# A change to a kernel

A Trainium2 kernel in raw Bass for eight cores. Each change is traced through the code before it is run; then its result is given, and at the end why.

## The inputs

From the reference program:

~~~python
kernel_name = 'mk_recurrent_d1_jaxref_1024_746985'
def setup_inputs(seed: int = 0):
    np.random.seed(seed)
    _w = jnp.asarray
    def _L0_attn_setup():
        import jax, jax.numpy as jnp
        import numpy as np
        N, B, C = (288, 64, 1024)
        H = 16
        P_PER_TASK = 4
        NUM_TASKS = 7
        def _prompt_mask(n, p, num_tasks, dtype):
            P = (num_tasks + 1) * p
            r = jnp.arange(n)[:, None]
            c = jnp.arange(n)[None, :]
            blocked = (c < P) & ~((r < P) & (r >= c // p * p))
            return jnp.where(blocked, -jnp.inf, 0.0).astype(dtype)
        key = jax.random.key(seed)
        k1, k2, k3 = jax.random.split(key, 3)
        x = jax.random.normal(k1, (N, B, C), dtype=jnp.float32)
        Wqkv = jax.random.normal(k2, (3 * C, C), dtype=jnp.float32) * 0.02
        bqkv = jnp.zeros((3 * C,), dtype=jnp.float32)
        Wproj = jax.random.normal(k3, (C, C), dtype=jnp.float32) * 0.02
        bproj = jnp.zeros((C,), dtype=jnp.float32)
        return {'x': x, 'Wqkv': Wqkv, 'bqkv': bqkv, 'Wproj': Wproj, 'bproj': bproj}
    _L0_attn_in = _L0_attn_setup()
    def _L0_ffn_setup():
        import jax, jax.numpy as jnp
        import numpy as np
        B, S, D_IN, D_OUT, N_COMP = (4, 2048, 1024, 1024, 8)
        key = jax.random.key(seed)
        kx, ksw, kcw = jax.random.split(key, 3)
        sel_lim = (6.0 / (D_IN + D_OUT * N_COMP)) ** 0.5
        comp_lim = (6.0 / (D_OUT + D_IN)) ** 0.5
        return {'x': jax.random.normal(kx, (B, S, D_IN), dtype=jnp.float32), 'sel_w': jax.random.uniform(ksw, (D_OUT * N_COMP, D_IN), minval=-sel_lim, maxval=sel_lim, dtype=jnp.float32), 'sel_b': jnp.zeros((D_OUT * N_COMP,), dtype=jnp.float32), 'comp_w': jax.random.uniform(kcw, (N_COMP, D_OUT, D_IN), minval=-comp_lim, maxval=comp_lim, dtype=jnp.float32), 'comp_b': jnp.zeros((N_COMP, D_OUT), dtype=jnp.float32)}
    _L0_ffn_in = _L0_ffn_setup()
    _d = {
        "L0_attn_x": _L0_attn_in["x"],
        "L0_attn_Wqkv": _L0_attn_in["Wqkv"],
        "L0_attn_bqkv": _L0_attn_in["bqkv"],
        "L0_attn_Wproj": _L0_attn_in["Wproj"],
        "L0_attn_bproj": _L0_attn_in["bproj"],
        "L0_ffn_sel_w": _L0_ffn_in["sel_w"],
        "L0_ffn_sel_b": _L0_ffn_in["sel_b"],
        "L0_ffn_comp_w": _L0_ffn_in["comp_w"],
        "L0_ffn_comp_b": _L0_ffn_in["comp_b"],
    }
    _x0 = _d["L0_attn_x"]
    _d["L0_attn_x"] = jax.random.normal(jax.random.fold_in(jax.random.key(seed), 1), (4, 4096, 1024), dtype=_x0.dtype)
    del _x0
    return _d
~~~

## The kernel

This version passes the check below.

~~~python
import numpy as np
from contextlib import ExitStack
import concourse.bass as bass
import concourse.mybir as mybir
from concourse.bass_utils import run_bass_kernel_spmd
F32 = mybir.dt.float32
BF16 = mybir.dt.bfloat16
U16 = mybir.dt.uint16
AF = mybir.ActivationFunctionType
ALU = mybir.AluOpType
AX = mybir.AxisListType
NCORES = 8
NSEQ = 4
IBC = 512
NT = 16
CM = 1024
KC = 8
NC = 8
HD = 64
SCALE = float(HD) ** -0.5
NCOMP = 8
NXT = 7
NRING = 8
NQKV = 96
NH = 128
NPIECE = 24 + 2 * 64 + 8
def half_of(h):
    return h // 16, (h // 2) % 8, h % 2
def cmp_steps(h):
    oc, w, half = half_of(h)
    return oc * 14 + (w - 1) * 2 + half + 1
def av_unit(h):
    j = (h - 6) // 3
    return j if h >= 6 and h % 3 == 0 and j < 32 else None
def proj_after(h):
    if h == NH - 1:
        return [5, 6, 7]
    return [(h - 107) // 4] if h >= 107 and (h - 107) % 4 == 0 else []
def group_order():
    groups = []
    for h in range(NH):
        groups += [("s", h), ("c", h)]
        for oc in proj_after(h):
            groups += [("p", 2 * oc), ("p", 2 * oc + 1)]
    return groups
def piece_order():
    pieces = [("q", i) for i in range(24)]
    for kind, at in group_order():
        if at % 2 == 0:
            pieces.append((kind, at // 2))
    return pieces
GROUPS = group_order()
PIECES = piece_order()
GROUP_AT = {g: i for i, g in enumerate(GROUPS)}
PIECE_AT = {g: i for i, g in enumerate(PIECES)}
def gate_at(h):
    g = h - 18
    if g < 0 or g % 16 > 1:
        return None
    return g // 16, g % 16
def qkv_unit(c, comp, tb):
    if c < 2:
        return tb * 6 + c * 3 + comp
    return 24 + (c - 2) * 12 + comp * 4 + tb
def build_program():
    nc = bass.Bass("TRN2", target_bir_lowering=False)
    x_h = nc.dram_tensor("x", [NSEQ, IBC, CM], F32, kind="ExternalInput").ap()
    w_h = nc.dram_tensor("w", [NPIECE, 128, 1024], F32, kind="ExternalInput").ap()
    xf_h = nc.dram_tensor("xf", [NC, 128, 2048], F32, kind="ExternalInput").ap()
    bt_h = nc.dram_tensor("btab", [128, 160], F32, kind="ExternalInput").ap()
    aw_h = nc.dram_tensor("awgt", [2, 2, 16, NSEQ, IBC], BF16, kind="Internal").ap()
    out_h = nc.dram_tensor("out", [NC, 128, 2048], F32, kind="ExternalOutput").ap()
    es0 = ExitStack()
    es_q = ExitStack()
    es_g = ExitStack()
    es_x = ExitStack()
    es_r = ExitStack()
    def sb(es, name, shape, dt):
        return es.enter_context(nc.sbuf_tensor(name, shape, dt))
    xnT = sb(es0, "xnT", [128, KC, 2048], BF16)
    ring = sb(es0, "ring", [128, NRING, KC, 128], BF16)
    Mx = sb(es0, "Mx", [128, 2, 1024], F32)
    Cb = sb(es0, "Cb", [128, 2, 1024], BF16)
    mask = sb(es0, "mask", [128, 2, 1024], U16)
    Aw = sb(es0, "Aw", [128, 1024], BF16)
    smd = sb(es0, "smd", [128, 1024], F32)
    smm = sb(es0, "smm", [128, 256], F32)
    smz = sb(es0, "smz", [128, 256], F32)
    smr = sb(es0, "smr", [128, 256], F32)
    abuf = sb(es0, "abuf", [128, 2, 2048], BF16)
    P2 = sb(es0, "P2", [128, 2048], BF16)
    T1 = sb(es0, "T1", [128, 1024], F32)
    ident = sb(es0, "ident", [128, 128], BF16)
    Zr = sb(es0, "Zr", [128, 62], BF16)
    bt = sb(es0, "bt", [128, 160], F32)
    eps_t = sb(es0, "eps_t", [128, 1], F32)
    bn6 = sb(es0, "bn6", [128, 2, 12], F32)
    mv = sb(es0, "mv", [128, NT, 2], F32)
    std = sb(es0, "std", [128, NT], F32)
    rstd = sb(es0, "rstd", [128, NT], F32)
    nmr = sb(es0, "nmr", [128, NT], F32)
    vA = sb(es0, "vA", [128, NC + 1, 2048], BF16)
    vT = vA[:, 1:NC + 1, :]
    attnT = vA[:, 0:NC, :]
    qk = sb(es_q, "qk", [128, 3, 2, 2048], BF16)
    prod = sb(es_q, "prod", [128, 2, 2048], BF16)
    es_q.close()
    Fg = sb(es_g, "Fg", [128, NC, 2, 1024], BF16)
    xt = sb(es_x, "xt", [128, NXT, CM], F32)
    xnb = sb(es_x, "xnb", [128, 2, CM], BF16)
    es_x.close()
    xre = sb(es_r, "xre", [128, 8, 1024], F32)
    es_r.close()
    es_g.close()
    outs = abuf[:].rearrange("p a f -> p (a f)").bitcast(F32).rearrange("p (a f) -> p a f", a=2)
    psum = [es0.enter_context(nc.psum_tensor(f"slot{i}", [128, 1024], F32)) for i in range(3)]
    aux = es0.enter_context(nc.psum_tensor("aux", [128, 1024], F32))
    def qkv_bank(u):
        return psum[(u % 6) // 2][:, (u % 2) * 512:(u % 2) * 512 + 512]
    def slot(kind, at):
        return psum[GROUP_AT[kind, at] % 3]
    def aux_bank(i):
        return aux[:, (i % 2) * 512:(i % 2) * 512 + 512]
    def sem(name):
        return es0.enter_context(nc.semaphore(name))
    const_ok = sem("const_ok")
    aw_out = sem("aw_out")
    ab_in = [sem("ab_in0"), sem("ab_in1")]
    bt_in = sem("bt_in")
    x_in = [sem(f"x_in{i}") for i in range(NXT)]
    stat_ok = sem("stat_ok")
    var_ok = sem("var_ok")
    std_ok = sem("std_ok")
    rsq_ok = sem("rsq_ok")
    rs_ok = sem("rs_ok")
    xn_ok = sem("xn_ok")
    tr_pe = sem("tr_pe")
    tr_out = sem("tr_out")
    w_in = [sem(f"w_in{i}") for i in range(NRING)]
    qkv_pe = sem("qkv_pe")
    qkv_out = sem("qkv_out")
    prod_ok = sem("prod_ok")
    sc_pe = sem("sc_pe")
    sm_step = sem("sm_step")
    dif_ok = sem("dif_ok")
    exp_ok = sem("exp_ok")
    a_ok = sem("a_ok")
    s_pe = sem("s_pe")
    c_pe = sem("c_pe")
    s0_out = sem("s0_out")
    c_out = sem("c_out")
    mask_ok = sem("mask_ok")
    max_ok = sem("max_ok")
    cp_ok = sem("cp_ok")
    p2_ok = sem("p2_ok")
    t1_ok = sem("t1_ok")
    av_ok = sem("av_ok")
    xr_in = [sem(f"xr_in{i}") for i in range(8)]
    fg_ok = sem("fg_ok")
    proj_pe = sem("proj_pe")
    gate_ok = sem("gate_ok")
    out_ok = sem("out_ok")
    o_done = [sem("o_done0"), sem("o_done1")]
    def rows_of(t):
        return t // 4, slice((t % 4) * 128, (t % 4) * 128 + 128)
    def sync_program(e):
        for t in range(NT):
            nn, rows = rows_of(t)
            if t >= NXT:
                e.wait_ge(xn_ok, t - NXT + 1)
            e.dma_start(out=xt[:, t % NXT, :], in_=x_h[nn, rows, :]).then_inc(x_in[t % NXT], 16)
            if t == 3:
                e.dma_start(out=bt[:], in_=bt_h).then_inc(bt_in, 16)
        e.wait_ge(tr_pe, NT)
        for p in range(8):
            load_rows(e, p)
        e.wait_ge(a_ok, 1)
        for bq in range(4):
            for n2 in range(2):
                e.dma_start(out=aw_h[n2, :, :, :, bq * 128:bq * 128 + 128].rearrange("a h m b -> (a h) m b"),
                            in_=Aw[bq * 32:bq * 32 + 32, n2 * 512:n2 * 512 + 512].rearrange("p (m b) -> p m b", m=NSEQ)
                            ).then_inc(aw_out, 16)
        e.wait_ge(aw_out, 128)
        for j in range(32):
            c, n = j // 4, j % 4
            if j >= 2:
                e.wait_ge(p2_ok, j - 1)
            for hh in range(2):
                e.dma_start(out=abuf[hh * 64:hh * 64 + 64, j % 2, :],
                            in_=aw_h[n // 2, n % 2, 2 * c + hh].rearrange("m b -> (m b)").unsqueeze(0).broadcast_to(
                                (64, 2048))).then_inc(ab_in[j % 2], 16)
        for p in range(14):
            store_rows(e, p)
            if p < 8:
                load_rows(e, p + 8)
        store_rows(e, 14)
        store_rows(e, 15)
        e.wait_ge(o_done[0], 16 * 8)
        e.wait_ge(o_done[1], 16 * 8)
    def load_rows(e, p):
        e.dma_start(out=xre[:, p % 8, :],
                    in_=xf_h[p // 2, :, (p % 2) * 1024:(p % 2) * 1024 + 1024]).then_inc(xr_in[p % 8], 16)
    def store_rows(e, p):
        e.wait_ge(out_ok, p + 1)
        e.dma_start(out=out_h[p // 2, :, (p % 2) * 1024:(p % 2) * 1024 + 1024],
                    in_=outs[:, p % 2, :]).then_inc(o_done[p % 2], 16)
    def tensor_program(e):
        def weight(i):
            return ring[:, i % NRING]
        def weight_wait(i):
            e.wait_ge(w_in[i % NRING], 16 * (i // NRING + 1))
        def tile_transposes(t):
            e.wait_ge(xn_ok, t + 1)
            if t >= 2:
                e.wait_ge(tr_out, t - 1)
            bank = aux_bank(t).bitcast(BF16)
            for k in range(KC):
                tr = e.transpose(bank[:, k * 128:(k + 1) * 128], xnb[:, t % 2, k * 128:(k + 1) * 128], ident[:])
            tr.then_inc(tr_pe, 1)
        def qkv_matmuls(c, comp, tb):
            u, i = qkv_unit(c, comp, tb), c * 3 + comp
            if u >= 6:
                e.wait_ge(qkv_out, u - 5)
            for k in range(KC):
                mm = e.matmul(qkv_bank(u), weight(i)[:, k, :], xnT[:, k, tb * 512:(tb + 1) * 512],
                              start=(k == 0), stop=(k == KC - 1))
            mm.then_inc(qkv_pe, 1)
        def score_matmuls(j):
            c, n = j // 4, j % 4
            e.wait_ge(prod_ok, j + 1)
            pj = prod[:, j % 2, :].rearrange("p (m b) -> p m b", m=NSEQ)
            row = (n % 2) * 16 + 2 * c
            for bq in range(4):
                mm = e.matmul(aux[bq * 32:bq * 32 + 32, (n // 2) * 512:(n // 2) * 512 + 512],
                              Zr[:, 30 - row:62 - row], pj[:, :, bq * 128:bq * 128 + 128],
                              start=(c == 0 and n % 2 == 0), stop=(c == NC - 1 and n % 2 == 1))
            mm.then_inc(sc_pe, 1)
        def slot_wait(kind, at):
            g = GROUP_AT[kind, at] - 3
            if g < 0:
                return
            kind, at = GROUPS[g]
            if kind == "c":
                e.wait_ge(c_out, at + 1)
            elif kind == "p":
                e.wait_ge(gate_ok, at + 1)
            elif half_of(at)[1] == 0:
                e.wait_ge(s0_out, half_of(at)[0] * 2 + at % 2 + 1)
            else:
                e.wait_ge(max_ok, cmp_steps(at))
        def half_matmuls(kind, at, rows):
            i = PIECE_AT[kind, at // 2]
            if at % 2 == 0:
                weight_wait(i)
            slot_wait(kind, at)
            ps = slot(kind, at)
            for q in range(2):
                tok = (at % 2) * 1024 + q * 512
                for k in range(KC):
                    mm = e.matmul(ps[:, q * 512:(q + 1) * 512], weight(i)[:, k, :], rows[:, k, tok:tok + 512],
                                  start=(k == 0), stop=(k == KC - 1))
            return mm
        e.wait_ge(const_ok, 6)
        for t in range(4):
            tile_transposes(t)
        for tb in range(4):
            e.wait_ge(tr_out, 4 * tb + 4)
            for i in range(6):
                if tb == 0:
                    weight_wait(i)
                qkv_matmuls(i // 3, i % 3, tb)
                if tb < 3 and i in (1, 2, 4, 5):
                    tile_transposes(4 * tb + 4 + (1, 2, 4, 5).index(i))
        for c in range(2, NC):
            for comp in range(3):
                weight_wait(c * 3 + comp)
                for tb in range(4):
                    qkv_matmuls(c, comp, tb)
                    at = comp * 4 + tb
                    if c == 2 and at % 3 == 2:
                        score_matmuls(2 * (at // 3))
                        score_matmuls(2 * (at // 3) + 1)
                    elif at % 3 == 2:
                        score_matmuls((c - 1) * 4 + at // 3)
        e.wait_ge(qkv_out, NQKV)
        for h in range(NH):
            half_matmuls("s", h, xnT).then_inc(s_pe, 1)
            if h == 0:
                score_matmuls(28)
                score_matmuls(29)
            half_matmuls("c", h, xnT).then_inc(c_pe, 1)
            if h == 0:
                score_matmuls(30)
                score_matmuls(31)
            for oc in proj_after(h):
                if oc == 0:
                    e.wait_ge(av_ok, 32)
                for half in range(2):
                    half_matmuls("p", 2 * oc + half, attnT).then_inc(proj_pe, 1)
    def scalar_program(e):
        def square_root(t):
            e.wait_ge(var_ok, t + 1)
            e.activation(std[:, t:t + 1], mv[:, t, 1:2], AF.Sqrt, bias=eps_t[:]).then_inc(std_ok, 1)
        def normalize(t):
            e.wait_ge(rs_ok, t + 1)
            if t >= 2:
                e.wait_ge(tr_pe, t - 1)
            e.activation(xnb[:, t % 2, :], xt[:, t % NXT, :], AF.Identity, scale=rstd[:, t:t + 1],
                         bias=nmr[:, t:t + 1]).then_inc(xn_ok, 1)
        def qkv_evict(c, comp, tb):
            u = qkv_unit(c, comp, tb)
            e.wait_ge(qkv_pe, u + 1)
            if comp < 2 and c >= 3:
                e.wait_ge(prod_ok, (c - 2) * 4)
            dst = vT[:, c, tb * 512:(tb + 1) * 512] if comp == 2 else qk[:, c % 3, comp, tb * 512:(tb + 1) * 512]
            e.activation(dst, qkv_bank(u), AF.Identity, bias=bt[:, c * 3 + comp:c * 3 + comp + 1]).then_inc(qkv_out, 1)
        def ffn_evict(h):
            oc, w, half = half_of(h)
            if w == 0:
                e.wait_ge(s_pe, h + 1)
                if oc:
                    e.wait_ge(max_ok, cmp_steps(h - 2))
                col = 24 + oc * 8
                e.activation(Mx[:, half, :], slot("s", h)[:], AF.Identity,
                             bias=bt[:, col:col + 1]).then_inc(s0_out, 1)
                dst = Fg[:, oc, half, :]
            else:
                if cmp_steps(h) > 2:
                    e.wait_ge(cp_ok, cmp_steps(h) - 2)
                dst = Cb[:, cmp_steps(h) % 2, :]
            e.wait_ge(c_pe, h + 1)
            col = 88 + oc * 8 + w
            e.activation(dst, slot("c", h)[:], AF.Identity, bias=bt[:, col:col + 1]).then_inc(c_out, 1)
        def gate(oc, half):
            e.wait_ge(cp_ok, oc * 14 + 12 + half + 1)
            e.activation(Fg[:, oc, half, :], Fg[:, oc, half, :], AF.Silu).then_inc(fg_ok, 1)
        e.wait_ge(const_ok, 6)
        square_root(0)
        for t in range(4):
            square_root(t + 1)
            normalize(t)
        e.wait_ge(bt_in, 16)
        for tb in range(4):
            for i in range(6):
                if tb < 3 and i in (0, 1, 3, 4):
                    t = 4 * tb + 4 + (0, 1, 3, 4).index(i)
                    if t + 1 < NT:
                        square_root(t + 1)
                    normalize(t)
                qkv_evict(i // 3, i % 3, tb)
        for c in range(2, NC):
            for comp in range(3):
                for tb in range(4):
                    qkv_evict(c, comp, tb)
        for h in range(NH):
            ffn_evict(h)
            if h == 1:
                e.wait_ge(dif_ok, 1)
                e.activation(smd[:], smd[:], AF.Exp, scale=SCALE).then_inc(exp_ok, 1)
            if gate_at(h):
                gate(*gate_at(h))
        gate(7, 0)
        gate(7, 1)
    def vector_program(e):
        def statistics(t):
            b = bn6[:, t % 2, :]
            e.wait_ge(x_in[t % NXT], 16 * (t // NXT + 1))
            if t >= 2:
                e.wait_ge(var_ok, t - 1)
            e.bn_stats(b[:, 0:6], xt[:, t % NXT, 0:512]).then_inc(stat_ok, 1)
            e.bn_stats(b[:, 6:12], xt[:, t % NXT, 512:1024]).then_inc(stat_ok, 1)
            e.wait_ge(stat_ok, 2 * t + 2)
            e.bn_aggr(mv[:, t, :], b).then_inc(var_ok, 1)
        def inverse_root(t):
            e.wait_ge(std_ok, t + 1)
            e.reciprocal(rstd[:, t:t + 1], std[:, t:t + 1]).then_inc(rsq_ok, 1)
            e.wait_ge(rsq_ok, t + 1)
            e.scalar_tensor_tensor(out=nmr[:, t:t + 1], in0=mv[:, t, 0:1], scalar=-1.0, in1=rstd[:, t:t + 1],
                                   op0=ALU.mult, op1=ALU.mult).then_inc(rs_ok, 1)
        def tile_evict(t):
            e.wait_ge(tr_pe, t + 1)
            e.tensor_copy(out=xnT[:, :, t * 128:(t + 1) * 128],
                          in_=aux_bank(t).bitcast(BF16).rearrange("p (k b) -> p k b", k=KC)).then_inc(tr_out, 1)
        def products(j):
            c, n = j // 4, j % 4
            e.wait_ge(qkv_out, qkv_unit(c, 1, 3) + 1)
            if j >= 2:
                e.wait_ge(sc_pe, j - 1)
            q_n = qk[:, c % 3, 0, n * 512:(n + 1) * 512].unsqueeze(1).broadcast_to((128, NSEQ, 512))
            e.tensor_tensor(out=prod[:, j % 2, :].rearrange("p (m b) -> p m b", m=NSEQ),
                            in0=qk[:, c % 3, 1, :].rearrange("p (m b) -> p m b", m=NSEQ),
                            in1=q_n, op=ALU.mult).then_inc(prod_ok, 1)
        def by_m(tile):
            return tile[:].rearrange("p (a m b) -> p a m b", a=2, m=NSEQ)
        def by_b(tile):
            return tile[:].rearrange("p (a m b) -> p a b m", a=2, m=NSEQ)
        def over_m(tile):
            return tile[:].rearrange("p (a b) -> p a b", a=2).unsqueeze(2).broadcast_to((128, 2, NSEQ, 128))
        def softmax_head():
            e.wait_ge(sc_pe, 32)
            e.tensor_reduce(out=smm[:], in_=by_b(aux), axis=AX.X, op=ALU.max).then_inc(sm_step, 1)
            e.wait_ge(sm_step, 1)
            e.tensor_tensor(out=by_m(smd), in0=by_m(aux), in1=over_m(smm), op=ALU.subtract).then_inc(dif_ok, 1)
        def softmax_tail():
            e.wait_ge(exp_ok, 1)
            e.tensor_reduce(out=smz[:], in_=by_b(smd), axis=AX.X, op=ALU.add).then_inc(sm_step, 1)
            e.wait_ge(sm_step, 2)
            e.reciprocal(smr[:], smz[:]).then_inc(sm_step, 1)
            e.wait_ge(sm_step, 3)
            e.tensor_tensor(out=by_m(Aw), in0=by_m(smd), in1=over_m(smr), op=ALU.mult).then_inc(a_ok, 1)
        def compare(h):
            oc, w, half = half_of(h)
            n = cmp_steps(h)
            ps = slot("s", h)
            col = 24 + oc * 8 + w
            e.wait_ge(s_pe, h + 1)
            if w == 1:
                e.wait_ge(s0_out, oc * 2 + half + 1)
            else:
                e.wait_ge(max_ok, n - 2)
            if n > 2:
                e.wait_ge(cp_ok, n - 2)
            e.scalar_tensor_tensor(out=mask[:, n % 2, :], in0=ps[:], scalar=bt[:, col:col + 1], in1=Mx[:, half, :],
                                   op0=ALU.add, op1=ALU.is_gt).then_inc(mask_ok, 1)
            e.wait_ge(mask_ok, n)
            e.scalar_tensor_tensor(out=Mx[:, half, :], in0=ps[:], scalar=bt[:, col:col + 1], in1=Mx[:, half, :],
                                   op0=ALU.add, op1=ALU.max).then_inc(max_ok, 1)
        def choose(h):
            oc, w, half = half_of(h)
            n = cmp_steps(h)
            e.wait_ge(c_out, h + 1)
            e.wait_ge(mask_ok, n)
            if n > 2:
                e.wait_ge(cp_ok, n - 2)
            e.copy_predicated(out=Fg[:, oc, half, :], mask=mask[:, n % 2, :],
                              data=Cb[:, n % 2, :]).then_inc(cp_ok, 1)
        def weigh_values(j):
            c, n = j // 4, j % 4
            e.wait_ge(ab_in[j % 2], 32 * (j // 2 + 1))
            if j:
                e.wait_ge(t1_ok, j)
            e.tensor_tensor(out=P2[:], in0=abuf[:, j % 2, :], in1=vT[:, c, :], op=ALU.mult).then_inc(p2_ok, 1)
            e.wait_ge(p2_ok, j + 1)
            if j:
                e.wait_ge(av_ok, j)
            e.tensor_tensor(out=T1[:], in0=P2[:, 0:1024], in1=P2[:, 1024:2048], op=ALU.add).then_inc(t1_ok, 1)
            e.wait_ge(t1_ok, j + 1)
            e.tensor_tensor(out=attnT[:, c, n * 512:(n + 1) * 512], in0=T1[:, 0:512], in1=T1[:, 512:1024],
                            op=ALU.add).then_inc(av_ok, 1)
        def epilogue(p):
            oc, half = p // 2, p % 2
            if p >= 2:
                e.wait_ge(o_done[p % 2], 16 * (p // 2))
            e.wait_ge(proj_pe, p + 1)
            e.wait_ge(fg_ok, p + 1)
            e.scalar_tensor_tensor(out=outs[:, p % 2, :], in0=slot("p", p)[:], scalar=bt[:, 152 + oc:153 + oc],
                                   in1=Fg[:, oc, half, :], op0=ALU.add, op1=ALU.mult).then_inc(gate_ok, 1)
            e.wait_ge(gate_ok, p + 1)
            e.wait_ge(xr_in[p % 8], 16 * (p // 8 + 1))
            e.tensor_tensor(out=outs[:, p % 2, :], in0=outs[:, p % 2, :], in1=xre[:, p % 8, :],
                            op=ALU.add).then_inc(out_ok, 1)
        for step in range(NT + 3):
            if step < NT:
                statistics(step)
            if 1 <= step <= NT:
                inverse_root(step - 1)
            if step >= 3:
                tile_evict(step - 3)
        e.wait_ge(bt_in, 16)
        for j in range(32):
            products(j)
        softmax_head()
        softmax_tail()
        for h in range(NH):
            oc, w, half = half_of(h)
            if w:
                compare(h)
            if av_unit(h) is not None:
                weigh_values(av_unit(h))
            if w:
                choose(h)
            for oc in proj_after(h):
                epilogue(2 * oc)
                epilogue(2 * oc + 1)
    def gpsimd_program(e):
        e.memset(eps_t[:], 1e-5).then_inc(const_ok, 1)
        e.memset(ident[:], 0.0).then_inc(const_ok, 1)
        e.memset(Zr[:], 0.0).then_inc(const_ok, 1)
        e.wait_ge(const_ok, 3)
        e.affine_select(out=ident[:], in_=ident[:], compare_op=ALU.not_equal, fill=1.0, base=0,
                        pattern=[[-1, 128]], channel_multiplier=1).then_inc(const_ok, 1)
        e.wait_ge(const_ok, 4)
        e.memset(Zr[0:64, 30:31], 1.0).then_inc(const_ok, 1)
        e.wait_ge(const_ok, 5)
        e.memset(Zr[64:128, 31:32], 1.0).then_inc(const_ok, 1)
        e.wait_ge(x_in[2], 16)
        for i in range(NPIECE):
            if i >= NRING:
                j = i - NRING
                if j < 24:
                    e.wait_ge(qkv_pe, qkv_unit(j // 3, j % 3, 3) + 1)
                else:
                    kind, at = PIECES[j]
                    e.wait_ge({"s": s_pe, "c": c_pe, "p": proj_pe}[kind], 2 * at + 2)
            e.dma_start(out=ring[:, i % NRING].rearrange("p k o -> p (k o)"),
                        in_=w_h[i]).then_inc(w_in[i % NRING], 16)
    with nc.Block() as block:
        block.sync(sync_program)
        block.tensor(tensor_program)
        block.scalar(scalar_program)
        block.vector(vector_program)
        block.gpsimd(gpsimd_program)
    es0.close()
    return nc
def _prep_inputs(L0_attn_x, L0_attn_Wqkv, L0_attn_bqkv, L0_attn_Wproj,
                 L0_attn_bproj, L0_ffn_sel_w, L0_ffn_sel_b, L0_ffn_comp_w,
                 L0_ffn_comp_b):
    f32 = np.float32
    def stationary(rows):
        return rows.T.reshape(KC, 128, 128).transpose(1, 0, 2).reshape(128, 1024)
    wqkv = np.asarray(L0_attn_Wqkv, dtype=f32).reshape(3, NC, 128, CM)
    sel = np.asarray(L0_ffn_sel_w, dtype=f32).reshape(NC, 128, NCOMP, CM)
    cmp_ = np.asarray(L0_ffn_comp_w, dtype=f32).reshape(NCOMP, NC, 128, CM)
    wproj = np.asarray(L0_attn_Wproj, dtype=f32).reshape(NC, 128, CM)
    w = []
    for kind, at in PIECES:
        if kind == "q":
            w.append(stationary(wqkv[at % 3, at // 3]))
        elif kind == "s":
            w.append(stationary(sel[at // 8, :, at % 8]))
        elif kind == "c":
            w.append(stationary(cmp_[at % 8, at // 8]))
        else:
            w.append(stationary(wproj[at]))
    w = np.ascontiguousarray(np.stack(w))
    bqkv = np.asarray(L0_attn_bqkv, dtype=f32).reshape(3, NC, 128).transpose(2, 1, 0).reshape(128, 24)
    bsel = np.asarray(L0_ffn_sel_b, dtype=f32).reshape(NC, 128, NCOMP).transpose(1, 0, 2).reshape(128, 64)
    bcmp = np.asarray(L0_ffn_comp_b, dtype=f32).reshape(NCOMP, NC, 128).transpose(2, 1, 0).reshape(128, 64)
    bproj = np.asarray(L0_attn_bproj, dtype=f32).reshape(NC, 128).T
    bt = np.ascontiguousarray(np.concatenate([bqkv, bsel, bcmp, bproj], axis=1))
    x = np.asarray(L0_attn_x, dtype=f32)
    in_maps = []
    for c in range(NCORES):
        xc = np.ascontiguousarray(x[:, c * IBC:(c + 1) * IBC, :])
        xf = np.ascontiguousarray(xc.reshape(NSEQ * IBC, CM).T.reshape(NC, 128, NSEQ * IBC))
        in_maps.append(dict(x=xc, xf=xf, w=w, btab=bt))
    return in_maps
def tokens_first(o):
    return np.ascontiguousarray(np.asarray(o).reshape(CM, NSEQ, IBC).transpose(1, 2, 0))
def kernel(**inputs):
    in_maps = _prep_inputs(**inputs)
    nc = build_program()
    res = run_bass_kernel_spmd(nc, in_maps, core_ids=list(range(NCORES)))
    return np.concatenate([tokens_first(r["out"]) for r in res.results], axis=1)
~~~

## The check

Each version is built for the chip and then run in the instruction-level simulator with its race detector on. The run must end, and the outputs must be finite and agree with the reference within bounds. A version can fail by a data race, a semaphore race, a deadlock, NaN or inf, wrong values, a read of memory that it has not written, or a refusal by the build. The simulator fills memory that was never written with NaN and refuses most reads of bytes that still belong to an earlier tile.

## Change 1, to the kernel above

~~~diff
--- before.py
+++ after.py
@@ -83,10 +83,6 @@
     Cb = sb(es0, "Cb", [128, 2, 1024], BF16)
     mask = sb(es0, "mask", [128, 2, 1024], U16)
     Aw = sb(es0, "Aw", [128, 1024], BF16)
-    smd = sb(es0, "smd", [128, 1024], F32)
-    smm = sb(es0, "smm", [128, 256], F32)
-    smz = sb(es0, "smz", [128, 256], F32)
-    smr = sb(es0, "smr", [128, 256], F32)
     abuf = sb(es0, "abuf", [128, 2, 2048], BF16)
     P2 = sb(es0, "P2", [128, 2048], BF16)
     T1 = sb(es0, "T1", [128, 1024], F32)
@@ -99,11 +95,11 @@
     std = sb(es0, "std", [128, NT], F32)
     rstd = sb(es0, "rstd", [128, NT], F32)
     nmr = sb(es0, "nmr", [128, NT], F32)
+    prod = sb(es0, "prod", [128, 4, 2048], BF16)
     vA = sb(es0, "vA", [128, NC + 1, 2048], BF16)
     vT = vA[:, 1:NC + 1, :]
     attnT = vA[:, 0:NC, :]
     qk = sb(es_q, "qk", [128, 3, 2, 2048], BF16)
-    prod = sb(es_q, "prod", [128, 2, 2048], BF16)
     es_q.close()
     Fg = sb(es_g, "Fg", [128, NC, 2, 1024], BF16)
     xt = sb(es_x, "xt", [128, NXT, CM], F32)
@@ -112,7 +108,9 @@
     xre = sb(es_r, "xre", [128, 8, 1024], F32)
     es_r.close()
     es_g.close()
-    outs = abuf[:].rearrange("p a f -> p (a f)").bitcast(F32).rearrange("p (a f) -> p a f", a=2)
+    abuf32 = abuf[:].rearrange("p a f -> p (a f)").bitcast(F32)
+    outs = abuf32.rearrange("p (a f) -> p a f", a=2)
+    smd, smm, smz, smr = abuf32[:, 0:1024], abuf32[:, 1024:1280], abuf32[:, 1280:1536], abuf32[:, 1536:1792]
     psum = [es0.enter_context(nc.psum_tensor(f"slot{i}", [128, 1024], F32)) for i in range(3)]
     aux = es0.enter_context(nc.psum_tensor("aux", [128, 1024], F32))
     def qkv_bank(u):
@@ -228,13 +226,16 @@
         def score_matmuls(j):
             c, n = j // 4, j % 4
             e.wait_ge(prod_ok, j + 1)
-            pj = prod[:, j % 2, :].rearrange("p (m b) -> p m b", m=NSEQ)
+            pj = prod[:, j % 4, :].rearrange("p (m b) -> p m b", m=NSEQ)
             row = (n % 2) * 16 + 2 * c
             for bq in range(4):
                 mm = e.matmul(aux[bq * 32:bq * 32 + 32, (n // 2) * 512:(n // 2) * 512 + 512],
                               Zr[:, 30 - row:62 - row], pj[:, :, bq * 128:bq * 128 + 128],
                               start=(c == 0 and n % 2 == 0), stop=(c == NC - 1 and n % 2 == 1))
             mm.then_inc(sc_pe, 1)
+        def chunk_scores(c):
+            for n in range(NSEQ):
+                score_matmuls(4 * c + n)
         def slot_wait(kind, at):
             g = GROUP_AT[kind, at] - 3
             if g < 0:
@@ -276,22 +277,16 @@
                 weight_wait(c * 3 + comp)
                 for tb in range(4):
                     qkv_matmuls(c, comp, tb)
-                    at = comp * 4 + tb
-                    if c == 2 and at % 3 == 2:
-                        score_matmuls(2 * (at // 3))
-                        score_matmuls(2 * (at // 3) + 1)
-                    elif at % 3 == 2:
-                        score_matmuls((c - 1) * 4 + at // 3)
+                    if (c, comp, tb) == (2, 0, 1):
+                        chunk_scores(0)
+                    if (comp, tb) == (1, 2):
+                        chunk_scores(c - 1)
         e.wait_ge(qkv_out, NQKV)
         for h in range(NH):
             half_matmuls("s", h, xnT).then_inc(s_pe, 1)
             if h == 0:
-                score_matmuls(28)
-                score_matmuls(29)
+                chunk_scores(NC - 1)
             half_matmuls("c", h, xnT).then_inc(c_pe, 1)
-            if h == 0:
-                score_matmuls(30)
-                score_matmuls(31)
             for oc in proj_after(h):
                 if oc == 0:
                     e.wait_ge(av_ok, 32)
@@ -323,6 +318,9 @@
                 col = 24 + oc * 8
                 e.activation(Mx[:, half, :], slot("s", h)[:], AF.Identity,
                              bias=bt[:, col:col + 1]).then_inc(s0_out, 1)
+                if h == 1:
+                    e.wait_ge(dif_ok, 1)
+                    e.activation(smd, smd, AF.Exp, scale=SCALE).then_inc(exp_ok, 1)
                 dst = Fg[:, oc, half, :]
             else:
                 if cmp_steps(h) > 2:
@@ -354,9 +352,6 @@
                     qkv_evict(c, comp, tb)
         for h in range(NH):
             ffn_evict(h)
-            if h == 1:
-                e.wait_ge(dif_ok, 1)
-                e.activation(smd[:], smd[:], AF.Exp, scale=SCALE).then_inc(exp_ok, 1)
             if gate_at(h):
                 gate(*gate_at(h))
         gate(7, 0)
@@ -384,30 +379,30 @@
         def products(j):
             c, n = j // 4, j % 4
             e.wait_ge(qkv_out, qkv_unit(c, 1, 3) + 1)
-            if j >= 2:
-                e.wait_ge(sc_pe, j - 1)
+            if j >= 4:
+                e.wait_ge(sc_pe, j - 3)
             q_n = qk[:, c % 3, 0, n * 512:(n + 1) * 512].unsqueeze(1).broadcast_to((128, NSEQ, 512))
-            e.tensor_tensor(out=prod[:, j % 2, :].rearrange("p (m b) -> p m b", m=NSEQ),
+            e.tensor_tensor(out=prod[:, j % 4, :].rearrange("p (m b) -> p m b", m=NSEQ),
                             in0=qk[:, c % 3, 1, :].rearrange("p (m b) -> p m b", m=NSEQ),
                             in1=q_n, op=ALU.mult).then_inc(prod_ok, 1)
         def by_m(tile):
-            return tile[:].rearrange("p (a m b) -> p a m b", a=2, m=NSEQ)
+            return tile.rearrange("p (a m b) -> p a m b", a=2, m=NSEQ)
         def by_b(tile):
-            return tile[:].rearrange("p (a m b) -> p a b m", a=2, m=NSEQ)
+            return tile.rearrange("p (a m b) -> p a b m", a=2, m=NSEQ)
         def over_m(tile):
-            return tile[:].rearrange("p (a b) -> p a b", a=2).unsqueeze(2).broadcast_to((128, 2, NSEQ, 128))
+            return tile.rearrange("p (a b) -> p a b", a=2).unsqueeze(2).broadcast_to((128, 2, NSEQ, 128))
         def softmax_head():
             e.wait_ge(sc_pe, 32)
-            e.tensor_reduce(out=smm[:], in_=by_b(aux), axis=AX.X, op=ALU.max).then_inc(sm_step, 1)
+            e.tensor_reduce(out=smm, in_=by_b(aux[:]), axis=AX.X, op=ALU.max).then_inc(sm_step, 1)
             e.wait_ge(sm_step, 1)
-            e.tensor_tensor(out=by_m(smd), in0=by_m(aux), in1=over_m(smm), op=ALU.subtract).then_inc(dif_ok, 1)
+            e.tensor_tensor(out=by_m(smd), in0=by_m(aux[:]), in1=over_m(smm), op=ALU.subtract).then_inc(dif_ok, 1)
         def softmax_tail():
             e.wait_ge(exp_ok, 1)
-            e.tensor_reduce(out=smz[:], in_=by_b(smd), axis=AX.X, op=ALU.add).then_inc(sm_step, 1)
+            e.tensor_reduce(out=smz, in_=by_b(smd), axis=AX.X, op=ALU.add).then_inc(sm_step, 1)
             e.wait_ge(sm_step, 2)
-            e.reciprocal(smr[:], smz[:]).then_inc(sm_step, 1)
+            e.reciprocal(smr, smz).then_inc(sm_step, 1)
             e.wait_ge(sm_step, 3)
-            e.tensor_tensor(out=by_m(Aw), in0=by_m(smd), in1=over_m(smr), op=ALU.mult).then_inc(a_ok, 1)
+            e.tensor_tensor(out=by_m(Aw[:]), in0=by_m(smd), in1=over_m(smr), op=ALU.mult).then_inc(a_ok, 1)
         def compare(h):
             oc, w, half = half_of(h)
             n = cmp_steps(h)
~~~

### Trace

1. Hunks in order.
   - `smd`, `smm`, `smz`, `smr` lose their own SBUF tensors.
   - `prod` goes from two slots in `es_q` to four slots in `es0`, placed before `vA`.
   - The four softmax names become float32 views of `abuf`, beside `outs`.
   - `score_matmuls` indexes `prod` by `j % 4`, and `chunk_scores(c)` issues four units.
   - Scores move to (2,0,1) for chunk 0, to (c,1,2) for chunk c-1, and to h=0 before the "c" half for chunk 7.
   - The Exp moves inside `ffn_evict(1)`, between its two evictions.
   - `products` waits `sc_pe >= j-3` from j=4.
   - The view helpers take APs instead of tensors.

2. Space. es0 in bytes per partition:
   - xnT 32768, ring 16384, Mx 8192, Cb 4096, mask 4096 and Aw 2048 give 67584.
   - abuf 8192, P2 4096 and T1 4096 bring it to 83968.
   - The small tensors add 1440, giving 85408.
   - prod 16384 and vA 36864 bring it to 138656.

   The tallest stack adds Fg 32768 and then xt plus xnb (28672 + 4096), or xre 32768, for 204192. The Trainium skill's SBUF page gives about 208 KiB usable. It fits with about 8,600 to spare.

3. Overlays. Formerly qk (24576) plus prod (8192) covered exactly the bytes of Fg. Now qk covers the first 24576 bytes of Fg, and the last 8192 overlay nothing. xt and xre begin after Fg, past the end of qk, so they still meet only each other. The xre loads remain behind `e.wait_ge(tr_pe, NT)`.

4. Could Fg be written while qk is still read? The first Fg write is `ffn_evict(0)` after `c_pe >= 1`. The tensor queue now runs s 0, `chunk_scores(7)`, c 0. `chunk_scores(7)` waits up to `prod_ok >= 32`, so when c_pe reaches 1 every product has finished reading qk. The ordering is tighter than before, when c 0 came ahead of scores 30 and 31. ScalarE's own qk writes are finished too: `e.wait_ge(qkv_out, NQKV)` stands before the first FFN matmul.

5. prod reuse. j=0..3 write slots 0..3 with no wait, and nothing else owns those bytes. j=4 writes slot 0 after `sc_pe >= 1`, and score 0 was that slot's reader. j=17 writes slot 1 after sc_pe 14, whose last counted unit is j=13, slot 1. j=31 writes slot 3 after sc_pe 28, unit 27, slot 3. sc_pe rides on the fourth matmul of each unit, and the skill's TensorE page says matmuls start and complete in program order, so the three earlier reads are covered. In the other direction, `e.wait_ge(prod_ok, j + 1)` precedes each read.

6. Can the grouped scores lock up the tensor queue?
   - At (2,0,1) the queue waits for prod_ok 4. Products 0..3 need qkv_out `qkv_unit(0,1,3)+1` = 20, and units 0..23 are already issued; their evictions wait on no product because c < 3.
   - At (2,1,2), chunk 1: products 4..7 need qkv_out 23 and sc_pe 1..4, already provided by chunk 0.
   - At (3,1,2), chunk 2: products 8..11 need qkv_out 24+4+3+1 = 32, all from c=2, and sc_pe 5..8 from chunk 1. ScalarE, meanwhile in c=3, needs only prod_ok 4.
   - At (7,1,2), chunk 6: qkv_out 80 and sc_pe up to 24, both from earlier work. ScalarE at c=7 asks for prod_ok 20.
   - At h=0, chunk 7: qkv_out 92 and sc_pe 25..28. All 96 units are out.

   Every wait points backward, so no cycle forms.

7. qk reuse. ScalarE's c=3 writes slot 0 after `prod_ok >= 4`, which is the end of chunk 0. c=7 writes slot 1 after prod_ok 20, the end of chunk 4, the previous user of slot 1. The product schedule moved, but this count still names the right reader.

8. The aux banks. Transposes use aux as well. At tb=3 the tensor queue waits `tr_out >= 16`, so all evictions precede the first score in c=2. Chunk 0 runs n=0 (start, bank 0), n=1 (accumulate), n=2 (start, bank 1), n=3. Each start clears its bank on one 32-partition quadrant, before any partial sum exists there, and no later start touches aux. VectorE reads aux only after sc_pe 32, and the FFN writes the other PSUM tensors. No bank is shared at that time.

9. The moved Exp. ScalarE at h=1 waits s_pe 2, evicts, then waits dif_ok 1. Does that stall something dif_ok needs? dif_ok needs sc_pe 32 and VectorE past product 31; sc_pe 32 precedes c_pe 1 on the tensor queue, and ScalarE already waited for c_pe 1 in h=0. VectorE waits in `softmax_tail` for exp_ok before its first `compare`, and ScalarE needs nothing from `compare` until then. c 1 takes slot 0 after s0_out 1, already given. The chain ends.

10. The overlay on abuf. In float32 columns smd takes 0..1023 (abuf row 0), and smm, smz and smr take 1024..1791 (row 1). Who else touches abuf in that period? The broadcast loads are the first, and they follow `e.wait_ge(a_ok, 1)` and `e.wait_ge(aw_out, 128)`. a_ok belongs to the multiply that makes the last reads of smd and smr. The smm read ended before dif_ok, the Exp before exp_ok, and the smz read before sm_step 3, all upstream of a_ok. The stores of `outs` come much later. Within the softmax, each dependent step keeps its wait: sm_step 1, exp_ok, sm_step 2, sm_step 3.

11. First writers and legality. smm is written by the reduce, smd by the subtract, smz by the second reduce and smr by the reciprocal, each before its reader. abuf starts at a multiple of 4, and the views are contiguous: 1024 columns split as 2×4×128, and 256 as 2×128. `aux[:]` and `Aw[:]` supply the APs that the helpers now expect. Each VectorE operation has at most one PSUM tensor input. `activation(smd, smd, ...)` receives SBUF APs.

12. Semaphore totals are unchanged: sc_pe 32, prod_ok 32, dif_ok 1, exp_ok 1, sm_step 3. Each has the same single incrementing engine. The scores' column placement through Zr and their ascending order in c are the same, so the values should be too.

13. Nothing found fails. The riskiest new access is the broadcast load into abuf row 0 over smd, closed by `e.wait_ge(a_ok, 1)`; next is product j=4 over prod slot 0, closed by `e.wait_ge(sc_pe, j - 3)`. The forecast is that the version passes.

Verdict before the run: it passes the check (chance of passing: 94 in 100).

### Result

The version passed the check. It also gave the right result on a Trainium2 chip.

## Why change 1 passed

A near version failed with a data race:

~~~text
RaceCondition: Single-core race (core 0)
WRITE(prod) without proper synchronization with prior op WRITE(xre) that updates xr_in0 to 16, but this WRITE only waited on xr_in0 >= 0. The prior op is SDMA packets on HWDGE queue of SP (qSPDynamicHW) engines 0,1,2,3,4,5,6,7,8,9,10,11,12,13,14,15 (#17 on engine 0).
Prior Instruction I-73 :  SP DMACopy out=[dt.float32@xre_set:[[8192, 128], [1, 1024]]] in=[dt.float32@xf_set:[[2048, 128], [1, 1024]]] queue=qSPDynamicHW mode=Copy oob_is_err=True cce_op=AluOpType.bypass single_packet=False ant_dge_precooked=True  update:S[xr_in0]+=16
[cut]
~~~

From that version to this one (the hunks that bear on the fault; 4 others are left out):

~~~diff
--- before.py
+++ after.py
@@ -100,9 +96,9 @@
     rstd = sb(es0, "rstd", [128, NT], F32)
     nmr = sb(es0, "nmr", [128, NT], F32)
+    prod = sb(es0, "prod", [128, 4, 2048], BF16)
     vA = sb(es0, "vA", [128, NC + 1, 2048], BF16)
     vT = vA[:, 1:NC + 1, :]
     attnT = vA[:, 0:NC, :]
     qk = sb(es_q, "qk", [128, 3, 2, 2048], BF16)
-    prod = sb(es_q, "prod", [128, 4, 2048], BF16)
     es_q.close()
     Fg = sb(es_g, "Fg", [128, NC, 2, 1024], BF16)
~~~

The change needs four `prod` slots, and where they lie decides it. `prod = sb(es0, "prod", [128, 4, 2048], BF16)` takes 16384 bytes per partition in `es0`, where nothing reuses them. Only qk remains in `es_q`: 24576 bytes, inside the 32768 of Fg, while `xre` begins after Fg.

The near version kept `prod = sb(es_q, "prod", [128, 4, 2048], BF16)`. There qk and `prod` end at 24576 + 16384 = 40960, so slots 2 and 3 lie at 32768 to 40960, on rows 0 and 1 of `xre`. The first eight `load_rows` calls are gated only by `e.wait_ge(tr_pe, NT)`, which the transposes meet before the scores begin, and `products` never waits on `xr_in`. The message names exactly this: WRITE(prod) after WRITE(xre), with `xr_in0` waited only to 0. Row 0 is slot 2, so the writer is likely a product with `j % 4 == 2`. The old two-slot `prod` ended at 32768, the end of Fg.

The deciding rule is in the code: stacks closed before later allocations share addresses, and an early DMA into shared bytes needs a wait on their last user.

The softmax views on `abuf` hold by `e.wait_ge(a_ok, 1)` before the broadcast loads.

The trace in hindsight. Step 3 decided it: `xre` begins past the end of qk, and `prod` has left the stack. Two steps hold a false clause. Step 3 says that `xt` and `xre` meet only each other, but row 7 of `xre` (bytes 28672 to 32768 past the end of Fg) covers `xnb`; the transposes are the readers of `xnb`, and `e.wait_ge(tr_pe, NT)` counts the last of them, so that close stands. Step 6: qkv_out "= 32, all from c=2". `qkv_unit(2, 1, 3) + 1` is 32, but 24 of those increments come from c = 0 and 1 and only 8 from c = 2. All 32 are issued before (3,1,2), so the close stands. The pass on the simulator and the correct chip result settle the doubts on space (204192 bytes), the queue order and the `abuf` views for this version. Step 13 ranked the `abuf` load as riskiest, but the near run shows the `prod` placement was the spot that broke. No step rested on left-out lines.

To carry over. When a buffer in a reused allocation stack grows, add up the stack's new end and check every later tensor it now reaches, above all one that a DMA fills early behind a wait that does not cover the grown buffer's users.
